# A change to a kernel

A Trainium2 kernel in raw Bass. Each change is traced through the code before it is run; then its result is given, and at the end why.

## The inputs

From the reference program:

~~~python
kernel_name = 'mk_metaformer_d1_conv_nhwc256_8ee2c2'
~~~

The reference program's inputs, by name, type and shape:

~~~text
x: float32 [4, 48, 48, 256]
L0_conv_sin: float32 [48, 48, 32]
L0_conv_cos: float32 [48, 48, 32]
L0_conv_mask: float32 [8, 2304, 2304]
L0_conv_Wq: float32 [256, 256]
L0_conv_bq: float32 [256]
L0_conv_Wk: float32 [256, 256]
L0_conv_bk: float32 [256]
L0_conv_Wv: float32 [256, 256]
L0_conv_bv: float32 [256]
L0_conv_dw_w: float32 [5, 5, 1, 256]
L0_conv_dw_b: float32 [256]
L0_conv_Wo: float32 [256, 256]
L0_conv_bo: float32 [256]
L0_ffn_W_gat: float32 [256, 16]
L0_ffn_att_src: float32 [4, 4]
L0_ffn_att_dst: float32 [4, 4]
L0_ffn_b_gat: float32 [16]
L0_ffn_ln_gamma: float32 [16]
L0_ffn_ln_beta: float32 [16]
L0_ffn_W1: float32 [4, 256, 512]
L0_ffn_b1: float32 [4, 512]
L0_ffn_W2: float32 [4, 512, 256]
L0_ffn_b2: float32 [4, 256]
L0_ffn_edge_index: int32 [2, 1048576]
~~~

## The kernel

This version passes the check below. Parts that the changes do not touch are left out, as marked.

~~~python
from contextlib import ExitStack
import numpy as np
import concourse.bass as bass
from concourse import mybir
F32 = mybir.dt.float32
F16 = mybir.dt.float16
BF16 = mybir.dt.bfloat16
I32 = mybir.dt.int32
I16 = mybir.dt.int16
U32 = mybir.dt.uint32
ALU = mybir.AluOpType
ACT = mybir.ActivationFunctionType
AX = mybir.AxisListType
REDUCE_MAX = bass.bass_isa.ReduceOp.max
B, H, W, C = 4, 48, 48, 256
NH, HD = 8, 32
N = H * W
M = B * N
P = 128
CC = C // P
TG = 3
GT = TG * P
GI = N // GT
NG = M // GT
GR = GT // W
PH, PW = H + 4, W + 4
VS = 3 * HD
V_SCALE = 64.0
P_SHIFT = 14 * float(np.log(2.0))
JM = N // P
NX, GF, GHD = 4, 512, 4
HF = GHD * NX
TR = HF + GHD
E = 1048576
EC = E // P
ET = 16
# ... lines 37 to 40 left out
FT = FG * P
# ... lines 42 to 47 left out
class Steps:
    def __init__(self, eng, sem, start=0):
        self.eng, self.sem, self.start, self.n = eng, sem, start, 0
    def __call__(self, ins, lag=0):
        self.mark(ins)
        if self.n > lag:
            self.eng.wait_ge(self.sem, self.start + self.n - lag)
# ... lines 55 to 57 left out
    def wait(self):
        self.eng.wait_ge(self.sem, self.start + self.n)
# ... lines 60 to 62 left out
    def sb(self, name, shape, dt=F32):
        return self.ctx.enter_context(self.nc.sbuf_tensor(f"{self.tag}_{name}", shape, dt))
    def ps(self, name, shape, dt=F32):
        return self.ctx.enter_context(self.nc.psum_tensor(f"{self.tag}_{name}", shape, dt))
    def sem(self, name):
        return self.ctx.enter_context(self.nc.semaphore(f"{self.tag}_{name}"))
def make_identity(pool, ident, sem):
    pool.memset(ident[:, :], 0.0).then_inc(sem, 1)
    pool.wait_ge(sem, 1)
    pool.affine_select(out=ident[:, :], in_=ident[:, :], compare_op=ALU.not_equal, fill=1.0,
                       base=0, pattern=[[-1, P]], channel_multiplier=1).then_inc(sem, 1)
def part_wait(eng, passed):
    eng.sem_inc(passed, 1)
# ... lines 76 to 83 left out
def reciprocal_root(dve, step, root, var, tmp, eps):
    step(dve.reciprocal(root[:, :], root[:, :]))
    step(dve.tensor_tensor(tmp[:, :], root[:, :], root[:, :], ALU.mult))
    step(dve.scalar_tensor_tensor(out=tmp[:, :], in0=var, scalar=eps, in1=tmp[:, :], op0=ALU.add, op1=ALU.mult))
    step(dve.tensor_scalar(tmp[:, :], tmp[:, :], -0.5, 1.5, ALU.mult, ALU.add))
    step(dve.tensor_tensor(root[:, :], root[:, :], tmp[:, :], ALU.mult))
def project_and_pack(nc, a, scr):
    BITS = EC.bit_length() - 1
    ctx = ExitStack()
    with ctx:
# ... lines 94 to 100 left out
        ident = s.sb("ident", [P, P])
# ... lines 102 to 105 left out
        cos = s.sb("cos", [P, N])
        sin = s.sb("sin", [P, N])
# ... lines 108 to 112 left out
        hi = [[s.sb(f"hi{i}{j}", [P, CC, GT], F16) for j in range(2)] for i in range(2)]
        lo = [[s.sb(f"lo{i}{j}", [P, CC, GT], F16) for j in range(2)] for i in range(2)]
        v_chan = [s.sb(f"v_chan{i}", [P, CC, GT]) for i in range(2)]
        v_tok = s.sb("v_tok", [P, TG, C])
        v_stack = [s.sb(f"v_stack{i}", [P, TG, NH, VS], F16) for i in range(2)]
# ... lines 118 to 122 left out
        before = s.sb("before", [P, EC], I16)
# ... lines 124 to 140 left out
        turn_done = s.sem("turn_done")
# ... lines 142 to 146 left out
        hi_ok = s.sem("hi_ok")
# ... lines 148 to 153 left out
        stored = [s.sem(f"stored{i}") for i in range(2)]
# ... lines 155 to 169 left out
        def _(sp):
            for par in range(2):
                sp.sem_inc(stored[par], 16)
            for i, n in enumerate(["Wq", "Wq_swap", "Wk", "Wk_swap", "Wv"]):
                sp.dma_start(w[i][:, :, :], a[n].rearrange("(k p) n -> p k n", p=P)).then_inc(const_in, 16)
            for i, n in enumerate(["bq", "bq_swap", "bk", "bk_swap", "bv"]):
                sp.dma_start(bias[:, i, :], a[n]).then_inc(const_in, 16)
            sp.dma_start(bv_row[:, :], a["bv_row"].to_broadcast([P, C])).then_inc(const_in, 16)
            for r in range(P // HD):
                sp.dma_start(cos[r * HD:(r + 1) * HD, :], a["cos"]).then_inc(const_in, 16)
                sp.dma_start(sin[r * HD:(r + 1) * HD, :], a["sin"]).then_inc(const_in, 16)
# ... lines 181 to 184 left out
            for b in range(B):
                sp.dma_start(scr["v_pad"].rearrange("(m p) b n -> b p m n", p=P)[b],
                             zeros[:, None, :].to_broadcast([P, CC, PH * PW])).then_inc(zeroed, 16)
            sp.wait_ge(zeroed, 1 + 16 * B)
            sp.wait_ge(ident_ok, 4)
            with sp.Fori(0, B) as b:
                with sp.Fori(0, GI // 2) as gp:
                    for par in range(2):
                        g = b * GI + gp * 2 + par
                        tok = g * GT
                        for i, name in enumerate(["q_parts", "k_parts"]):
                            dst = scr[name].rearrange("(m h) (s d) n -> s m h d n", m=CC, d=HD)
                            sp.wait_ge(parts_ok, 2 * g + i + 1)
                            for sl, part in enumerate([hi, hi, lo, lo] if i == 0 else [hi, lo, hi, lo]):
                                for m in range(CC):
                                    sp.dma_start(dst[sl, m, :, :, bass.ds(tok, GT)], part[i][par][:, m, :])\
                                        .then_inc(stored[par], 16)
                        sp.wait_ge(v_ok, g + 1)
                        dst = scr["v_pad"].rearrange("(m p) b (r w) -> m p b r w", p=P, w=PW)
                        for m in range(CC):
                            sp.dma_start(dst[m, :, b, bass.ds(gp * 2 * GR + par * GR + 2, GR), 2:2 + W],
                                           v_chan[par][:, m, :].rearrange("p (r w) -> p r w", w=W))\
                                .then_inc(stored[par], 16)
                        dst = scr["v_stack"].rearrange("b h p (g k) -> b g p h k", k=TG * VS)
                        for t in range(TG):
                            sp.dma_start(dst[b, gp * 2 + par, :, :, t * VS:(t + 1) * VS],
                                           v_stack[par][:, t, :, :]).then_inc(stored[par], 16)
            for par in range(2):
                sp.wait_ge(stored[par], 16 + 16 * STORES * NG // 2)
# ... lines 214 to 219 left out
        def _(pool):
            make_identity(pool, ident, ident_ok)
            for i in range(2):
                pool.memset(v_stack[i][:, :, :, 2 * HD:], 1.0).then_inc(ident_ok, 1)
            with pool.Fori(0, NG // 2) as i:
# ... lines 225 to 232 left out
        def _(pe):
# ... lines 234 to 237 left out
            with pe.Fori(0, NG // 2) as i:
                for par in range(2):
# ... lines 240 to 242 left out
                    for t in range(TG):
                        for m in range(CC):
                            last = pe.transpose(t_ps[:, m, t * P:(t + 1) * P], x_norm[par][:, t, m * P:(m + 1) * P],
                                                ident[:, :])
                    last.then_inc(turn_done, 1)
                    pe.wait_ge(turn_done, g + 1)
                    pe.sem_inc(norm_free, 1)
                    pe.wait_ge(xT_ok, 2 + 2 * g + 2)
                    for n in range(12):
# ... lines 252 to 256 left out
                        if n < 10:
                            wi, m = (n % 4, n // 4) if n < 8 else (4, n - 8)
                            for k in range(CC):
                                last = pe.matmul(o_ps[:, bank, :GT], w[wi][:, k, m * P:(m + 1) * P], xT[:, k, :],
                                                 start=(k == 0), stop=(k == CC - 1))
                        else:
                            for t in ([0, 1] if n == 10 else [2]):
                                for k in range(CC):
                                    last = pe.matmul(o_ps[:, bank, (t % 2) * C:(t % 2 + 1) * C],
                                                     xT[:, k, t * P:(t + 1) * P], w[4][:, k, :],
                                                     start=(k == 0), stop=(k == CC - 1))
                        last.then_inc(lin_done, 1)
        @block.scalar
        def _(act):
# ... lines 271 to 273 left out
            act.mul(bias[:, 2:4, :], bias[:, 2:4, :], HD ** -0.5).then_inc(act_const, 1)
# ... lines 275 to 277 left out
            with act.Fori(0, NG // 2) as i:
                for par in range(2):
# ... lines 280 to 282 left out
                    act.wait_ge(turn_done, g + 1)
                    for m in range(CC):
                        if m == 0:
                            act.wait_ge(lin_done, 12 + 12 * g)
                        act.activation(xT[:, m, :], t_ps[:, m, :GT], ACT.Identity).then_inc(xT_ok, 1)
                    for n in range(8):
# ... lines 289 to 292 left out
                        act.activation(lin[:, wi, m, :], o_ps[:, wi, :GT], ACT.Identity, bias=bias[:, wi, m:m + 1],
                                       scale=1.0 if wi < 2 else HD ** -0.5).then_inc(lin_taken, 1)
                    act.wait_ge(stored[par], 16 + 16 * STORES * i)
                    for m in range(CC):
                        act.wait_ge(lin_done, 12 + 12 * g + 9 + m)
                        act.activation(v_chan[par][:, m, :], o_ps[:, 4 + m, :GT], ACT.Identity,
                                       bias=bias[:, 4, m:m + 1]).then_inc(v_rows_taken, 1)
                    for n in range(2):
                        act.wait_ge(turned_ok, 2 * g + n + 1)
                        act.activation(hi[n][par][:, :, :], turned[n][:, :, :], ACT.Identity).then_inc(hi_ok, 1)
                    act.wait_ge(v_tok_ok, g + 1)
                    act.activation(v_stack[par][:, :, :, 0:HD], v_tok[:, :, :].rearrange("p t (h d) -> p t h d", d=HD),
                                   ACT.Identity, scale=V_SCALE).then_inc(v_hi_ok, 1)
        @block.vector
        def _(dve):
# ... lines 308 to 316 left out
            def normalise(g, i, par, started):
# ... lines 318 to 324 left out
                for t in range(TG):
                    last = dve.tensor_scalar(x_norm[par][:, t, :], x_in[par][:, t, :], mean_var[:, t, 0:1],
                                             rstd[:, t:t + 1], ALU.subtract, ALU.mult)
                last.then_inc(norm_ok, 1)
# ... lines 329 to 331 left out
            def edge_keys():
                dve.wait_ge(edge_in, 32)
                pack(dve.tensor_scalar(dropped[:, :], key[:, :], float(M), None, ALU.is_ge))
                pack(dve.tensor_tensor_scan(before[:, :], dropped[:, :], dropped[:, :], 0.0, ALU.add, ALU.max))
# ... lines 336 to 338 left out
                dve.tensor_scalar(kept[:, :], before[:, EC - 1:EC], -1.0, float(EC), ALU.mult, ALU.add).then_inc(kept_ok, 1)
# ... lines 340 to 351 left out
            for g in range(NG):
# ... lines 353 to 361 left out
                here = bass.ds(g % GI * GT, GT)
                dve.wait_ge(stored[par], 16 + 16 * STORES * i)
                for n in range(2):
# ... lines 365 to 367 left out
                    step(dve.tensor_tensor(turned[n][:, :, :], lin[:, 2 * n, :, :],
                                           cos[:, None, here].to_broadcast([P, CC, GT]), ALU.mult))
                    dve.tensor_tensor(turned[n][:, :, :], turned[n][:, :, :], tmp[:, :, :],
                                      ALU.add).then_inc(turned_ok, 1)
                    dve.wait_ge(turned_ok, 2 * g + n + 1)
                    dve.sem_inc(lin_free, 1)
                dve.wait_ge(lin_done, 12 + 12 * g + 12)
                dve.tensor_tensor(v_tok[:, 0:2, :], o_ps[:, 4, :].rearrange("p (t c) -> p t c", t=2),
                                  bv_row[:, None, :].to_broadcast([P, 2, C]), ALU.add).then_inc(v_rows_taken, 1)
                dve.tensor_tensor(v_tok[:, 2, :], o_ps[:, 5, 0:C], bv_row[:, :], ALU.add)\
                    .then_inc(v_rows_taken, 1)
                dve.wait_ge(v_rows_taken, 4 * g + 8)
                dve.sem_inc(v_tok_ok, 1)
                for n in range(2):
                    dve.wait_ge(hi_ok, 2 * g + n + 1)
                    dve.tensor_tensor(lo[n][par][:, :, :], turned[n][:, :, :], hi[n][par][:, :, :],
                                      ALU.subtract).then_inc(parts_ok, 1)
                dve.wait_ge(parts_ok, 2 * g + 2)
                dve.wait_ge(v_hi_ok, g + 1)
                for t in range(TG):
                    step(dve.scalar_tensor_tensor(
                        out=v_stack[par][:, t, :, HD:2 * HD],
                        in0=v_tok[:, t, :].rearrange("p (h d) -> p h d", d=HD), scalar=V_SCALE,
                        in1=v_stack[par][:, t, :, 0:HD], op0=ALU.mult, op1=ALU.subtract))
                dve.sem_inc(v_ok, 1)
            move(NG // 2 - 1)
            for bit in range(NG // 2, BITS):
                find_movers(bit)
                move(bit)
            pack(dve.memset(tail[:, :], 0))
            dve.wait_ge(most_ok, 1)
# ... lines 399 to 411 stand in the diff
        q_sb = [s.sb(f"q{b}", [P, GT], F16) for b in range(B)]
# ... lines 413 to 425 stand in the diff
        turn_ps = [s.ps(f"turn{i}", [P, 512]) for i in range(T_RING)]
        out_ps = s.ps("out_ps", [P, 512])
        ident_ok = s.sem("ident_ok")
        q_in = [s.sem(f"q_in{b}") for b in range(B)]
        k_in = [s.sem(f"k_in{b}") for b in range(B)]
        v_in = [s.sem(f"v_in{b}") for b in range(B)]
        mask_in = [s.sem(f"mask_in{t}") for t in range(TG)]
        score_done = s.sem("score_done")
        score_taken = s.sem("score_taken")
        max_ok = s.sem("max_ok")
        exp_ok = s.sem("exp_ok")
# ... lines 437 to 447 stand in the diff
            for b in range(B):
                if b == 3:
                    for t in range(TG):
                        if not first:
                            sp.wait_ge(score_taken, 2 + SPI * it - UC + 3 * t + 3)
                        sp.dma_start(mask[t][:, :], a["mask"].rearrange("h (g t p) m -> h g t p m", t=TG, p=P)[h, g, t])\
                            .then_inc(mask_in[t], 16)
                if not first:
                    sp.wait_ge(score_done, SPI * it - SPI + UC * b + UC)
                sp.dma_start(q_sb[b][:, :], scr["q_parts"][h, :, bass.ds(g * GT + b * N, GT)]).then_inc(q_in[b], 16)
                if new_head:
                    sp.dma_start(k_sb[b][:, :], scr["k_parts"][h, :, b * N:(b + 1) * N]).then_inc(k_in[b], 16)
            if new_head:
                for b in range(B):
                    if not first:
                        sp.wait_ge(av_done, PART_RING + JPI * it - JPI + JPU * (b + 1))
                    sp.dma_start(v_sb[b][:, :, :], scr["v_stack"][b, h].rearrange("p (j v) -> p j v", v=VS))\
                        .then_inc(v_in[b], 16)
        @block.sync
        def _(sp):
            loads(sp, 0, 0, True, True)
            with sp.Fori(1, GI) as g:
                loads(sp, 0, g, False, False)
            with sp.Fori(1, NH) as h:
                loads(sp, h, 0, True, False)
                with sp.Fori(1, GI) as g:
                    loads(sp, h, g, False, False)
# ... lines 475 to 493 stand in the diff
                b, c = k // UC, k % UC
                if not (static and it >= ITER):
                    t, part = c // 3, c % 3
                    if c == 0:
                        pe.wait_ge(q_in[b], it * 16 + 16)
                        pe.wait_ge(k_in[b], h * 16 + 16)
                    pe.wait_ge(score_taken, it * SPI + k + 1)
                    for c0, n in ((0, 512), (512, KC - 512)):
                        last = pe.matmul(score_ps[k % 2][:, c0:c0 + n], q_sb[b][:, t * P:(t + 1) * P],
                                         k_sb[b][:, part * KC + c0:part * KC + c0 + n], start=True, stop=True)
                    last.then_inc(score_done, 1)
                for jj in range(2):
                    j = 2 * (k - TURN_LAG) + jj
                    if not (static and not 0 <= it * JPI + j < ITER * JPI):
# ... lines 508 to 533 stand in the diff
            with pe.Fori(1, GI) as g:
                pe_steps(pe, 0, g, False, g, range(SPI))
            with pe.Fori(1, NH) as h:
                pe_steps(pe, h, 0, True, h * GI, range(SPI))
                with pe.Fori(1, GI) as g:
                    pe_steps(pe, h, g, False, h * GI + g, range(SPI))
            pe_steps(pe, NH, 0, True, ITER, DRAIN)
        def act_steps(act, it, ks):
            static = isinstance(it, int)
            for k in ks:
                e = k - EXP_LAG
                if not (static and not 0 <= it * SPI + e < ITER * SPI):
                    b, c = e // UC % B, e % UC
# ... lines 547 to 562 stand in the diff
                            ub = u % B
                            act.wait_ge(av_done, PART_RING + it * JPI + (u + 1) * JPU)
                            act.wait_ge(stored[ub % 2], 48 * (it * 2 + u // 2))
                            act.activation(out_sb[ub % 2][:, :], out_ps[:VS, :GT], ACT.Identity).then_inc(evac_ok, 1)
        @block.scalar
        def _(act):
            act_steps(act, 0, range(SPI))
            with act.Fori(1, ITER) as it:
                act_steps(act, it, range(SPI))
            act_steps(act, ITER, DRAIN)
        def dve_steps(dve, it, ks):
            static = isinstance(it, int)
            for k in ks:
                b, c = k // UC, k % UC
                if not (static and it >= ITER):
                    t, part = c // 3, c % 3
                    if b == 0 and part == 0:
                        dve.wait_ge(mask_in[t], it * 16 + 16)
# ... lines 581 to 587 stand in the diff
                    if part == 2:
                        dve.wait_ge(score_taken, 2 + it * SPI + k + 1)
                        part_wait(dve, passed)
                        dve.tensor_tensor_reduce(out=junk[:, :], in0=row_max[b % 2][:, t, :], in1=shift[:, :],
                                                 scale=-1.0, scalar=3e38, op0=ALU.add, op1=ALU.min,
# ... lines 593 to 599 stand in the diff
                                          hi[tj % PART_RING][:, :], ALU.subtract).then_inc(lo_ok, 1)
# ... lines 601 to 607 stand in the diff
            with dve.Fori(1, ITER) as it:
                dve_steps(dve, it, range(SPI))
            dve_steps(dve, ITER, DRAIN)
def mix_and_normalise(nc, a, scr):
    TAPS = 25
    PE_TAPS = list(range(13, TAPS))
    DVE_TAPS = list(range(13))
    WIN = (GR + 4) * PW
    NP = len(PE_TAPS)
    ctx = ExitStack()
    with ctx:
        s = Space(nc, ctx, "mix")
        att = [s.sb(f"att{i}", [P, 3, CC, GT]) for i in range(2)]
        denom = s.sb("denom", [P, NH * M // P])
        win = [s.sb(f"win{i}", [P, CC, WIN]) for i in range(2)]
        x_res = [s.sb(f"x_res{i}", [P, TG, C]) for i in range(2)]
        acc = s.sb("acc", [P, CC, GT])
        yT = [s.sb(f"yT{i}", [P, CC, GT]) for i in range(2)]
        x2 = [s.sb(f"x2{i}", [P, TG, C]) for i in range(2)]
        x_norm = s.sb("x_norm", [P, TG, C])
        tT = [s.sb(f"tT{i}", [P, CC, GT]) for i in range(2)]
        node = [s.sb(f"node{i}", [P, TG, HF + 2 * GHD]) for i in range(2)]
        prod = s.sb("prod", [P, 2, TG, HF])
        stats = s.sb("stats", [P, TG, 6])
        mean_var = s.sb("mean_var", [P, TG, 2])
        rstd = s.sb("rstd", [P, TG])
        newton = s.sb("newton", [P, TG])
        eps = s.sb("eps", [P, 1])
        ident = s.sb("ident", [P, P])
        diag = s.sb("diag", [P, CC, NP, P])
        taps = s.sb("taps", [P, CC, TAPS])
# ... lines 639 to 664 left out
        turn_done = s.sem("turn_done")
# ... lines 666 to 668 left out
        stored = [s.sem(f"stored{i}") for i in range(2)]
# ... lines 670 to 678 left out
        def _(sp):
# ... lines 680 to 687 left out
            sp.dma_start(denom[:, :], scr["att_sum"].rearrange("h (q n) -> (h q) n", q=P // NH)).then_inc(denom_in, 16)
# ... lines 689 to 691 left out
            def load(b, gi, g, par):
                for k in range(2):
                    sp.dma_start(att[par][:, k, :, :],
                                 scr["att"].rearrange("k (m p) n -> k p m n", p=P)[k, :, :, bass.ds(g * GT, GT)])\
                        .then_inc(in_ready[par], 16)
                for m in range(CC):
                    sp.dma_start(att[par][:, 2, m, :],
                                 scr["denom"].rearrange("(m h) n -> m h n", m=CC)[m, :, None, bass.ds(g * GT, GT)]
                                 .to_broadcast([P // HD, HD, GT])).then_inc(in_ready[par], 16)
                sp.dma_start(win[par][:, :, :],
                             scr["v_pad"].rearrange("(m p) b n -> b p m n", p=P)[b, :, :, bass.ds(gi * (GR * PW), WIN)])\
                    .then_inc(in_ready[par], 16)
            with sp.Fori(0, B) as b:
                with sp.Fori(0, GI // 2) as gp:
                    for par in range(2):
                        sp.wait_ge(in_free, b * GI + gp * 2 + par + 1)
                        load(b, gp * 2 + par, b * GI + gp * 2 + par, par)
# ... lines 709 to 711 left out
        def _(pool):
            make_identity(pool, ident, ident_ok)
            pool.wait_ge(const_in, 16 * NCONST)
            with pool.Fori(0, NG // 2) as i:
                for par in range(2):
# ... lines 717 to 720 left out
                    pool.tensor_tensor(x_res[par][:, :, :], x_res[par][:, :, :],
                                       bo_row[:, None, :].to_broadcast([P, TG, C]), ALU.add).then_inc(x_res_ok, 1)
        def pairs(eng, step, last):
            for par in range(2):
                step(par, 0, par, par == 0)
            with eng.Fori(1, NG // 2) as i:
                for par in range(2):
                    step(2 * i + par, i, par, False)
            last()
        @block.scalar
        def _(act):
            def turn(g, i, par):
                act.wait_ge(turn_done, g + 1)
                for m in range(CC):
                    act.activation(tT[par][:, m, :], t_ps[:, m, :GT], ACT.Identity).then_inc(tT_ok, 1)
                act.wait_ge(tT_ok, 2 * g + 2)
                act.dma_start(tT_v[:, :, bass.ds(g * GT, GT)], tT[par][:, :, :]).then_inc(stored[par], 16)
                act.wait_ge(node_ok, g + 1)
                act.dma_start(node_v[g], node[par][:, :, :]).then_inc(stored[par], 16)
            def one(g, i, par, first):
                act.wait_ge(x2_ok, g + 1)
                act.dma_start(x2_v[g], x2[par][:, :, :]).then_inc(stored[par], 16)
# ... lines 743 to 747 left out
            for par in range(2):
                act.wait_ge(stored[par], 48 * NG // 2)
        @block.tensor
        def _(pe):
            def conv(g, i, par):
                pe.wait_ge(in_ready[par], 80 * i + 80)
                for m in range(CC):
                    view = win[par][:, m, :].rearrange("p (r w) -> p r w", w=PW)
                    for n, q in enumerate(PE_TAPS):
                        last = pe.matmul(conv_ps[m][:, :GT], diag[:, m, n, :],
                                         view[:, q // 5:q // 5 + GR, q % 5:q % 5 + W],
                                         start=(n == 0), stop=(n == NP - 1))
                last.then_inc(conv_done, 1)
            def turn(g, par):
                pe.wait_ge(norm_ok, g + 1)
                for t in range(TG):
                    for m in range(CC):
                        last = pe.transpose(t_ps[:, m, t * P:(t + 1) * P], x_norm[:, t, m * P:(m + 1) * P], ident[:, :])
                last.then_inc(turn_done, 1)
                pe.wait_ge(tT_ok, 2 * g + 2)
                for t in range(TG):
                    for k in range(CC):
                        last = pe.matmul(h_ps[:, t, :], tT[par][:, k, t * P:(t + 1) * P], w_gat[:, k, :],
                                         start=(k == 0), stop=(k == CC - 1))
                last.then_inc(h_done, 1)
            def one(g, i, par, first):
# ... lines 774 to 776 left out
                for t in range(TG):
                    for k in range(CC):
                        last = pe.matmul(o_ps[:, t, :], yT[par][:, k, t * P:(t + 1) * P], wo[:, k, :],
                                         start=(k == 0), stop=(k == CC - 1))
                last.then_inc(o_done, 1)
# ... lines 782 to 789 left out
        def _(dve):
# ... lines 791 to 798 left out
            for m in range(CC):
                for n, q in enumerate(PE_TAPS):
                    last = dve.tensor_scalar(diag[:, m, n, :], ident[:, :], taps[:, m, q:q + 1], None, ALU.mult)
            last.then_inc(const_ok, 1)
            def mix(g, i, par):
                dve.wait_ge(in_ready[par], 80 * i + 80)
                step(dve.tensor_tensor(att[par][:, 0, :, :], att[par][:, 0, :, :], att[par][:, 1, :, :], ALU.add))
                step(dve.scalar_tensor_tensor(out=acc[:, :, :], in0=att[par][:, 0, :, :], scalar=1.0 / V_SCALE,
                                              in1=att[par][:, 2, :, :], op0=ALU.mult, op1=ALU.mult))
                for q in DVE_TAPS:
                    for m in range(CC):
                        view = win[par][:, m, :].rearrange("p (r w) -> p r w", w=PW)
                        sums = acc[:, m, :].rearrange("p (r w) -> p r w", w=W)
                        step(dve.scalar_tensor_tensor(out=sums, in0=view[:, q // 5:q // 5 + GR, q % 5:q % 5 + W],
                                                      scalar=taps[:, m, q:q + 1], in1=sums,
                                                      op0=ALU.mult, op1=ALU.add), lag=1)
                step.wait()
                dve.wait_ge(conv_done, g + 1)
                for m in range(CC):
                    dve.scalar_tensor_tensor(out=yT[par][:, m, :], in0=conv_ps[m][:, :GT], scalar=dw_b[:, m:m + 1],
                                             in1=acc[:, m, :], op0=ALU.add, op1=ALU.add).then_inc(yT_ok, 1)
                dve.wait_ge(yT_ok, 2 * g + 2)
                dve.sem_inc(in_free, 1)
            def features(g, par):
# ... lines 823 to 827 left out
                for k in range(2):
                    last = dve.tensor_reduce(node[par][:, :, HF + k * GHD:HF + (k + 1) * GHD],
                                             prod[:, k, :, :].rearrange("p t (h x) -> p t h x", x=NX), AX.X, ALU.add)
                last.then_inc(node_ok, 1)
# ... lines 832 to 835 left out
            def one(g, i, par, first):
# ... lines 837 to 839 left out
                if not (isinstance(i, int) and i == 0):
                    dve.wait_ge(stored[par], 48 * i)
                dve.tensor_tensor(x2[par][:, :, :], o_ps[:, 0:TG, :], x_res[par][:, :, :], ALU.add).then_inc(x2_ok, 1)
# ... lines 843 to 851 left out
                for t in range(TG):
                    last = dve.tensor_scalar(x_norm[:, t, :], x2[par][:, t, :], mean_var[:, t, 0:1],
                                             rstd[:, t:t + 1], ALU.subtract, ALU.mult)
                last.then_inc(norm_ok, 1)
# ... lines 856 to 860 left out
def aggregate(nc, a, scr):
# ... lines 862 to 866 left out
    AROWS = LO * TR
# ... lines 868 to 871 left out
    with ctx:
# ... lines 873 to 885 left out
        lo = s.sb("lo", [P, ET])
        hi = s.sb("hi", [P, ET])
# ... lines 888 to 893 left out
        part = [s.sb(f"part{i}", [P, ET, TR], F16) for i in range(3)]
        one_lo = s.sb("one_lo", [P, ET, LO], F16)
        spread = [[s.sb(f"spread{i}{k}", [P, ET, LO, TR], F16) for k in range(3)] for i in range(2)]
        one_hi = [s.sb(f"one_hi{i}", [P, HI], F16) for i in range(B_RING)]
        iota_i = s.sb("iota_i", [P, HI], I32)
        iota_hi = s.sb("iota_hi", [P, HI], F16)
        iota_f = s.sb("iota_f", [P, ET])
        zeros = s.sb("zeros", [P, 512], F16)
# ... lines 902 to 910 left out
        ident = s.sb("ident", [P, P])
# ... lines 912 to 955 left out
        evac_ok = s.sem("evac_ok")
# ... lines 957 to 962 left out
        stored = s.sem("stored")
        block = ctx.enter_context(nc.Block())
        def edge_loop(eng, body, group=None):
            most = eng.value_load(counts[0:1, 0:1], min_val=0, max_val=EC)
            with eng.Fori(0, NFG) as c:
                with eng.If(c * PAIR < most):
                    body(c, True)
                if group is not None:
                    with eng.If(c * PAIR >= most):
                        group(c)
            with eng.If(most > NFG * PAIR):
                with eng.Fori(0, OUTER) as o:
                    with eng.If((o * INNER + NFG) * PAIR < most):
                        with eng.Fori(0, INNER) as n:
                            with eng.If((o * INNER + n + NFG) * PAIR < most):
                                body(o * INNER + n + NFG, False)
        def by_range(eng, loop):
            eng.wait_ge(wide_ok, 1)
            is_wide = eng.value_load(wide[0:1, 0:1], min_val=0, max_val=1)
# ... lines 982 to 986 left out
        def _(sp):
            sp.dma_start(counts[:, :], scr["counts"]).then_inc(const_in, 16)
            sp.dma_start(nodes[:, :, :], scr["nodes"].rearrange("(t p) f -> p t f", p=P)).then_inc(const_in, 16)
            for dst, n in ((b_gat, "b_gat"), (gamma, "ln_gamma"), (beta, "ln_beta")):
                sp.dma_start(dst[:, :], a[n].to_broadcast([P, HF])).then_inc(const_in, 16)
# ... lines 992 to 1030 left out
            sp.dma_start(scr["gates"].rearrange("(t p) f -> p t f", p=P), gates[:, :, :]).then_inc(stored, 16)
            sp.wait_ge(stored, 16)
# ... lines 1033 to 1083 left out
        def _(pe):
# ... lines 1085 to 1092 left out
            def hide(g, e):
                if e == 0:
                    pe.wait_ge(t_in, 16 * g + 16)
                for c in range(FC):
                    for k in range(CC):
                        last = pe.matmul(h_ps[:, c, :FT], w1[:, k, e, c * P:(c + 1) * P], tT[:, k, :],
                                         start=(k == 0), stop=(k == CC - 1))
                    last.then_inc(h_done, 1)
            def output(g, e):
                pe.wait_ge(gelu_ok, (g * NX + e) * FC + FC)
                pe.wait_ge(y_taken, g * NX + e + 1)
                for t in range(FG):
                    for c in range(FC):
                        last = pe.matmul(y_ps[:, t, :], hidden[:, c, t * P:(t + 1) * P], w2[:, e, c, :],
                                         start=(c == 0), stop=(c == FC - 1))
                last.then_inc(y_done, 1)
# ... lines 1109 to 1112 left out
            def edges(parts, dt):
                def body(c, with_group):
                    for par in range(2):
                        pe.wait_ge(spread_ok, 2 * c + par + 1)
                        for t in range(ET):
                            pe.wait_ge(one_ok, (2 * c + par) * ET + t + 1)
                            for k in range(parts):
                                weights = spread[par][k][:, t, :, :].rearrange("p l f -> p (l f)")
                                for n in range(3):
                                    last = pe.matmul(acc[:AROWS, n, :], weights.bitcast(dt),
                                                     one_hi[t % B_RING][:, n * 512:(n + 1) * 512].bitcast(dt),
                                                     start=False, stop=False, skip_group_check=True)
                            last.then_inc(tile_done, 1)
# ... lines 1126 to 1131 left out
            for n in range(3):
                last = pe.matmul(acc[:AROWS, n, :], zeros[:, 0:AROWS], zeros[:, :], start=False, stop=True,
                                 skip_group_check=True)
            last.then_inc(acc_done, 1)
            pe.wait_ge(evac_ok, 1)
# ... lines 1137 to 1143 left out
        def _(dve):
# ... lines 1145 to 1203 left out
            def take_output(g, e):
                dve.wait_ge(y_stored[e % 2], 16 + 16 * (g * (NX // 2) + e // 2))
                dve.wait_ge(y_done, 1 + g * NX + e + 1)
                dve.tensor_tensor(y[e % 2][:, :, :], y_ps[:, :, :],
                                  b2_row[:, e, None, :].to_broadcast([P, FG, C]), ALU.add).then_inc(y_taken, 1)
            def process(n, i, par, parts, dt, g):
# ... lines 1210 to 1224 left out
                whole = val
                for k in range(parts - 1):
                    step(dve.tensor_copy(pieces[k], whole[:, :, :]))
                    last = k == parts - 2
                    step(dve.tensor_tensor(pieces[k + 1] if last else rest[:, :, :], whole[:, :, :], pieces[k],
                                           ALU.subtract))
                    whole = rest
# ... lines 1232 to 1265 left out
            dve.tensor_copy(acc_sb[:, :].rearrange("p (n c) -> p n c", n=3), acc[:AROWS, :, :]).then_inc(evac_ok, 1)
# ... lines 1267 to 1312 left out
def combine(nc, scr, out):
    RING = 4
    ctx = ExitStack()
    with ctx:
# ... lines 1317 to 1323 left out
        stored = [s.sem(f"stored{i}") for i in range(RING)]
# ... lines 1325 to 1330 left out
        def _(sp):
            sp.dma_start(gates[:, :, :], scr["gates"].rearrange("(t p) f -> p t f", p=P)).then_inc(gates_in, 16)
            for r in range(RING):
                sp.sem_inc(stored[r], 16)
            with sp.Fori(0, NFG // RING) as i:
                for r in range(RING):
                    sp.wait_ge(stored[r], 16 + 16 * i)
# ... lines 1338 to 1340 left out
        def _(act):
            with act.Fori(0, NFG // RING) as i:
                for r in range(RING):
                    act.wait_ge(total_ok, i * RING + r + 1)
                    act.dma_start(out_v[i * RING + r], total[r][:, :, :]).then_inc(stored[r], 16)
            for r in range(RING):
                act.wait_ge(stored[r], 16 + 16 * NFG // RING)
# ... lines 1348 to 1389 left out
def metaformer(nc, a, out):
# ... lines 1391 to 1398 left out
    scr = {n: nc.dram_tensor(f"scr_{n}", shape, dt, kind="Internal").ap() for n, (shape, dt) in shapes.items()}
# ... lines 1400 to 1417 left out
~~~

## The check

Each version is built for the chip and then run in the instruction-level simulator with its race detector on. The run must end, and the outputs must be finite and agree with the reference within bounds. A version can fail by a data race, a semaphore race, a deadlock, NaN or inf, wrong values, a read of memory that it has not written, or a refusal by the build. The simulator fills memory that was never written with NaN and refuses most reads of bytes that still belong to an earlier tile.

## Change 1, to the kernel above

~~~diff
--- before.py
+++ after.py
@@ -399,13 +399,14 @@
             pack(dve.tensor_copy(count[:, 0:1], most[:, :]))
             dve.tensor_copy(count[:, 1:2], kept[:, :]).then_inc(packed, 1)
 def attend(nc, a, scr):
+    WHOLE = (4, 10, 16)
     UC = 9
     KC = N // 3
-    EXP_LAG, TURN_LAG, AV_LAG = 3, 12, 3
+    EXP_LAG, TURN_LAG, AV_LAG = 4, 15, 4
     SPI = B * UC
     JPU, JPI = JM, B * JM
     ITER = NH * GI
-    T_RING, PART_RING = 3, 6
+    T_RING, PART_RING = 3, 9
     ctx = ExitStack()
     with ctx:
         s = Space(nc, ctx, "att")
@@ -413,13 +414,16 @@
         k_sb = [s.sb(f"k{b}", [P, N], F16) for b in range(B)]
         v_sb = [s.sb(f"v{b}", [P, JM, VS], F16) for b in range(B)]
         mask = [s.sb(f"mask{t}", [P, N]) for t in range(TG)]
-        prob = [s.sb(f"prob{i}", [P, TG, N]) for i in range(2)]
+        prob = [s.sb(f"prob{b}", [P, TG, N]) for b in range(B)]
         row_max = [s.sb(f"row_max{i}", [P, TG, 3]) for i in range(2)]
         neg_max = [s.sb(f"neg_max{i}", [P, TG]) for i in range(2)]
         shift = s.sb("shift", [P, 3])
         junk = s.sb("junk", [P, 3])
-        hi = [s.sb(f"hi{i}", [P, GT], F16) for i in range(PART_RING)]
-        lo = [s.sb(f"lo{i}", [P, GT], F16) for i in range(PART_RING)]
+        pair = [s.sb(f"pair{i}", [P, 2 * GT], F16) for i in range(PART_RING)]
+        hi = [p[:, 0:GT] for p in pair]
+        lo = [p[:, GT:] for p in pair]
+        whole = [p[:, :].bitcast(F32) for p in pair]
+        v_whole = [s.sb(f"v_whole{b}", [P, len(WHOLE), VS]) for b in range(B)]
         out_sb = [s.sb(f"out{i}", [VS, GT]) for i in range(2)]
         ident = s.sb("ident", [P, P])
         score_ps = [s.ps(f"score{i}", [P, 1024]) for i in range(2)]
@@ -437,11 +441,19 @@
         turn_done = s.sem("turn_done")
         hi_ok = s.sem("hi_ok")
         lo_ok = s.sem("lo_ok")
+        v_whole_ok = s.sem("v_whole_ok")
         av_done = s.sem("av_done")
         evac_ok = s.sem("evac_ok")
         stored = [s.sem(f"stored{i}") for i in range(2)]
         shift_ok = s.sem("shift_ok")
         passed = s.sem("passed")
+        def splits(j):
+            return j // JPU * (JPU - len(WHOLE)) + sum(1 for k in range(j % JPU) if k not in WHOLE)
+        def wait_chunk(eng, it, j):
+            if j % JPU in WHOLE:
+                eng.wait_ge(hi_ok, it * JPI + j + 1)
+            else:
+                eng.wait_ge(lo_ok, it * splits(JPI) + splits(j + 1))
         block = ctx.enter_context(nc.Block())
         def loads(sp, h, g, new_head, first):
             it = h * GI + g
@@ -475,19 +487,49 @@
         @block.gpsimd
         def _(pool):
             make_identity(pool, ident, ident_ok)
+            for b in range(B):
+                pool.memset(v_whole[b][:, :, HD:2 * HD], 0.0)
+                pool.memset(v_whole[b][:, :, 2 * HD:], 1.0)
+            def unit(h, g, b):
+                if isinstance(g, int):
+                    pool.wait_ge(v_in[b], h * 16 + 16)
+                    for i, j in enumerate(WHOLE):
+                        last = pool.tensor_tensor(v_whole[b][:, i, 0:HD], v_sb[b][:, j, 0:HD], v_sb[b][:, j, HD:2 * HD],
+                                                  ALU.add)
+                    last.then_inc(v_whole_ok, 1)
+                u = (h * GI + g) * B + b
+                pool.wait_ge(evac_ok, u + 1)
+                dst = scr["att"].rearrange("k (h d) n -> h k d n", d=HD)
+                for k in range(2):
+                    pool.dma_start(dst[h, k, :, bass.ds(g * GT + b * N, GT)],
+                                   out_sb[b % 2][k * HD:(k + 1) * HD, :]).then_inc(stored[b % 2], 16)
+                pool.dma_start(scr["att_sum"][bass.ds(h, 1), bass.ds(g * GT + b * N, GT)],
+                               out_sb[b % 2][2 * HD:2 * HD + 1, :]).then_inc(stored[b % 2], 16)
             with pool.Fori(0, NH) as h:
-                with pool.Fori(0, GI) as g:
+                for b in range(B):
+                    unit(h, 0, b)
+                with pool.Fori(1, GI) as g:
                     for b in range(B):
-                        u = (h * GI + g) * B + b
-                        pool.wait_ge(evac_ok, u + 1)
-                        dst = scr["att"].rearrange("k (h d) n -> h k d n", d=HD)
-                        for k in range(2):
-                            pool.dma_start(dst[h, k, :, bass.ds(g * GT + b * N, GT)],
-                                           out_sb[b % 2][k * HD:(k + 1) * HD, :]).then_inc(stored[b % 2], 16)
-                        pool.dma_start(scr["att_sum"][bass.ds(h, 1), bass.ds(g * GT + b * N, GT)],
-                                       out_sb[b % 2][2 * HD:2 * HD + 1, :]).then_inc(stored[b % 2], 16)
+                        unit(h, g, b)
             for i in range(2):
                 pool.wait_ge(stored[i], 48 * ITER * B // 2)
+        def multiply(pe, h, new_head, it, j):
+            ab, aj = j // JPU % B, j % JPU
+            if aj == 0:
+                pe.wait_ge(v_in[ab], h * 16 + (0 if new_head and j < 0 else 16))
+                if not (isinstance(it, int) and it * B + j // JPU == 0):
+                    pe.wait_ge(evac_ok, it * B + j // JPU)
+            wait_chunk(pe, it, j)
+            if aj in WHOLE:
+                if aj == WHOLE[0]:
+                    pe.wait_ge(v_whole_ok, h * B + (B if not new_head else ab + 1 if j >= 0 else ab + 1 - B))
+                last = pe.matmul(out_ps[:VS, :GT], v_whole[ab][:, WHOLE.index(aj), :],
+                                 whole[aj % PART_RING], start=(aj == 0), stop=(aj == JPU - 1))
+            else:
+                for part in (hi, lo):
+                    last = pe.matmul(out_ps[:VS, :GT], v_sb[ab][:, aj, :], part[aj % PART_RING],
+                                     start=(aj == 0 and part is hi), stop=(aj == JPU - 1 and part is lo))
+            last.then_inc(av_done, 1)
         def pe_steps(pe, h, g, new_head, it, ks):
             static = isinstance(it, int)
             for k in ks:
@@ -508,26 +550,21 @@
                         tb, tj = j // JPU % B, j % JPU
                         if tj == 0:
                             pe.wait_ge(exp_ok, it * SPI + (j // JPU) * UC + UC)
-                        pe.wait_ge(lo_ok, it * JPI + j + 1)
+                        if not (static and it * JPI + j < T_RING):
+                            wait_chunk(pe, it, j - T_RING)
                         for t in range(TG):
                             last = pe.transpose(turn_ps[tj % T_RING][:, t * P:(t + 1) * P],
-                                                prob[tb % 2][:, t, tj * P:(tj + 1) * P], ident[:, :])
+                                                prob[tb][:, t, tj * P:(tj + 1) * P], ident[:, :])
                         last.then_inc(turn_done, 1)
                     j -= AV_LAG
-                    if not (static and not 0 <= it * JPI + j < ITER * JPI):
-                        ab, aj = j // JPU % B, j % JPU
-                        if aj == 0:
-                            pe.wait_ge(v_in[ab], h * 16 + (0 if new_head and j < 0 else 16))
-                            pe.wait_ge(evac_ok, it * B + j // JPU)
-                        pe.wait_ge(lo_ok, T_RING + it * JPI + j + 1)
-                        for part in (hi, lo):
-                            last = pe.matmul(out_ps[:VS, :GT], v_sb[ab][:, aj, :], part[aj % PART_RING][:, :],
-                                             start=(aj == 0 and part is hi), stop=(aj == JPU - 1 and part is lo))
-                        last.then_inc(av_done, 1)
-        DRAIN = range(0, TURN_LAG + 2)
+                    if not (static and not 0 <= it * JPI + j < ITER * JPI) and j % JPU > 0:
+                        if j % JPU == 1:
+                            multiply(pe, h, new_head, it, j - 1)
+                        multiply(pe, h, new_head, it, j)
+        DRAIN = range(0, TURN_LAG + (AV_LAG + 1) // 2)
         @block.tensor
         def _(pe):
-            pe.sem_inc(turn_done, 2 * JPU)
+            pe.sem_inc(turn_done, JPI)
             pe.sem_inc(av_done, PART_RING)
             pe.wait_ge(ident_ok, 2)
             pe_steps(pe, 0, 0, True, 0, range(SPI))
@@ -547,16 +584,17 @@
                     t, part = c // 3, c % 3
                     if part == 0:
                         act.wait_ge(max_ok, it * B * TG + e // 3 + 1)
-                    span = prob[b % 2][:, t, part * KC:(part + 1) * KC]
+                    span = prob[b][:, t, part * KC:(part + 1) * KC]
                     act.activation(span, span, ACT.Exp, bias=neg_max[b % 2][:, t:t + 1]).then_inc(exp_ok, 1)
                 for jj in range(2):
                     j = 2 * (k - TURN_LAG) + jj
                     if not (static and not 0 <= it * JPI + j < ITER * JPI + AV_LAG):
                         tj = j % JPU
                         if not (static and not 0 <= it * JPI + j < ITER * JPI):
-                            act.wait_ge(turn_done, 2 * JPU + it * JPI + j + 1)
+                            act.wait_ge(turn_done, JPI + it * JPI + j + 1)
                             act.wait_ge(av_done, it * JPI + j + 1)
-                            act.activation(hi[tj % PART_RING][:, :], turn_ps[tj % T_RING][:, :GT], ACT.Identity)\
+                            part = (whole if tj in WHOLE else hi)[tj % PART_RING]
+                            act.activation(part[:, :], turn_ps[tj % T_RING][:, :GT], ACT.Identity)\
                                 .then_inc(hi_ok, 1)
                         if tj == AV_LAG - 1 and not (static and it * JPI + j < JPU):
                             u = j // JPU - 1
@@ -581,7 +619,7 @@
                     dve.wait_ge(score_done, it * SPI + k + 1)
                     dve.wait_ge(turn_done, it * JPI + b * JPU + (part + 1) * JPU // 3)
                     part_wait(dve, passed)
-                    dve.tensor_tensor_reduce(out=prob[b % 2][:, t, part * KC:(part + 1) * KC],
+                    dve.tensor_tensor_reduce(out=prob[b][:, t, part * KC:(part + 1) * KC],
                                              in0=score_ps[k % 2][:, :KC], in1=mask[t][:, part * KC:(part + 1) * KC],
                                              scale=1.0, scalar=-3e38, op0=ALU.add, op1=ALU.max,
                                              accum_out=row_max[b % 2][:, t, part:part + 1]).then_inc(score_taken, 1)
@@ -593,7 +631,7 @@
                                                  accum_out=neg_max[b % 2][:, t:t + 1]).then_inc(max_ok, 1)
                 for jj in range(2):
                     j = 2 * (k - TURN_LAG) + jj
-                    if not (static and not 0 <= it * JPI + j < ITER * JPI):
+                    if not (static and not 0 <= it * JPI + j < ITER * JPI) and j % JPU not in WHOLE:
                         tj = j % JPU
                         dve.wait_ge(hi_ok, it * JPI + j + 1)
                         dve.tensor_tensor(lo[tj % PART_RING][:, :], turn_ps[tj % T_RING][:, :GT],
@@ -601,7 +639,6 @@
         @block.vector
         def _(dve):
             dve.sem_inc(score_taken, 2)
-            dve.sem_inc(lo_ok, T_RING)
             dve.memset(shift[:, :], -P_SHIFT).then_inc(shift_ok, 1)
             dve.wait_ge(shift_ok, 1)
             dve_steps(dve, 0, range(SPI))
~~~

### Trace

1. Hunks in order.
 - Constants: `WHOLE = (4, 10, 16)`. EXP/TURN/AV lags become 4, 15, 4, and `PART_RING` becomes 9.
 - Buffers: `prob` has four buffers. `pair` is F16 `[P, 768]` with views `hi`, `lo` and `whole` (F32). `v_whole` is four of `[P, 3, 96]` F32.
 - New semaphore `v_whole_ok`, with helpers `splits` and `wait_chunk`.
 - Pool: memsets of `v_whole`, and `unit` with adds at g = 0, then the evac wait and the stores.
 - PE: `multiply` with waits on `v_in`, `evac_ok`, `v_whole_ok` and chunk waits. Chunk 0 is delayed to chunk 1. The preset of `turn_done` goes to `JPI`.
 - ACT: writes `whole` or `hi`.
 - DVE: skips WHOLE chunks; the `lo_ok` preset is gone.

2. Numbers. N = 48*48 = 2304 and GT = 384, so GI = 6, JPU = JM = 18, JPI = 72, SPI = 36, ITER = 48, KC = 768.

3. Space. `prob` 4*27648 = 110592; `mask` 27648; `k_sb` 18432; `v_sb` 13824; `pair` 9*1536 = 13824; `v_whole` 4608; `q_sb` 3072; `out_sb` 3072; `ident` 512. The sum is 195584 bytes plus a few hundred. The Trainium skill's SBUF page gives about 208 KiB usable, or 212992 bytes, so this fits by more than 16 KiB. PSUM is unchanged: 4 score banks, 3 turn banks and 1 out bank.

4. Values of the whole path. Are rows 0:32 and 32:64 of the output still correct? `v_whole` holds hi+lo in 0:HD, 0.0 in HD:2*HD and 1.0 above. The mix kernel adds `att[..., 0]` and `att[..., 1]`, so V*64 sits in the first half and zero in the second. Row 64 still takes the probability sum. The arithmetic holds. Both operands of this matmul are F32 and both of the split one are F16.

5. Ring of parts. Slot is `aj % 9`, and 18 is a multiple of 9, so slot and chunk number agree across units. ACT waits `av_done >= it*JPI + j + 1` with a preset of 9, so multiply j-9 is complete before slot reuse. A `whole` write covers both halves of the pair, and that multiply read both.

6. Turn ring. Transpose j into slot `tj % 3` needs chunk j-3 consumed. `wait_chunk(pe, it, j - T_RING)` waits `hi_ok` for whole chunks and `lo_ok` for split ones. `splits(18)` = 15 and `splits(72)` = 60. For j = -3 (aj 15), `splits(-2)` = -15 + 14 = -1: chunk 15 is followed in its unit by chunk 17 as the only later split, so the count is right.

7. `neg_max` has two buffers while the `turn_done` preset now allows a distance of four units. Can DVE overwrite `neg_max[0]` for b = 2 while ACT still reads it for b = 0? DVE writes it at k = 20. At k = 19 it waited `hi_ok` for j = 9, which ACT issued after exp e = 15. ACT is strict FIFO by the PSUM page of the Trainium skill, and unit 0 ends at e = 8. The lo waits cover it.

8. `prob[b]` reuse: the DVE wait `it*JPI + b*JPU + (part + 1)*JPU // 3` against a preset of 72 means chunks of the same b one iteration ago, 6 chunks per 768 columns. That matches the four buffers.

9. Now `v_whole_ok`. Pool, h = 0, executes `unit(h, 0, b)` for b = 0..3 in order. Each does: wait `v_in[b]`; three adds; `last.then_inc(v_whole_ok, 1)`; then `pool.wait_ge(evac_ok, u + 1)`. So the count goes 1, then evac of unit 0, 2, evac of unit 1, 3, evac of unit 2, 4. The fourth increment comes only after `evac_ok >= 3`.

10. PE, iteration it = 0, `new_head` True. Multiplies take j = 2(k-15)+jj-4. At k = 17, slot 5 gives j = 1, which also does j = 0. j = 4 waits `0*4 + ab + 1` = 1, which is met. j = 22 (unit 1) waits 2; evac of unit 0 has to come first. ACT evacuates unit 0 at slot 21, needing 18 multiplies. PE issues multiply 17 after transpose 21, and multiply 18 comes with slot 23. So no cycle there. The last step k = 35 has slots 40 and 41: j = 36 is held, then j = 37 runs 36 and 37. Unit 2 has two of its 18 chunks multiplied when the iteration ends.

11. PE, it = 1, through `pe_steps(pe, 0, g, False, g, range(SPI))`, so `new_head` is False and h = 0. k = 0: slots -30 and -29, multiplies -34 and -33 (aj 2, 3 of unit 2). k = 1: slot -28, multiply j = -32. `j // JPU` = -2, so ab = 2; `j % JPU` = 4 = `WHOLE[0]`. The wait is `h * B + (B if not new_head ...)` = 4.

12. Can `v_whole_ok` reach 4 here? Pool has put in the third increment and stands at `evac_ok >= 3` for unit 2. That evac is `act.wait_ge(av_done, PART_RING + it * JPI + (u + 1) * JPU)`; for unit 2 it needs 9 + 54 = 63, all chunks 36..53. PE has finished only through j = 39 and is blocked before j = 40, so `av_done` is 9 + 40 = 49. PE waits for Pool, Pool for ACT's evac, ACT for PE. No other engine increments `v_whole_ok`.

13. Could Pool have moved ahead on another schedule? Its stream is in order and the b = 3 add sits behind the b = 2 evac wait, so no timing changes the cycle. The `new_head` branch for h >= 1, at j = -32, gives `h*4 - 1`, which is harmless. Only the not-new-head branch at g = 1 asks for all four increments too early.

14. Remaining places. `v_whole[b]` rewriting on a new head follows `v_in[b]`, whose load waits `av_done` for that unit, so it is ordered. The drain has 17 steps: its last slots are 2*(16-15)+1 = 3, giving multiply j = -1, the final one, and the evac of the last unit at tj = 3. That is complete.

15. Weighing. Buffers, rings and values close. The wait for `v_whole_ok >= 4` during unit 2 of head 0 cannot be satisfied, certain on every schedule, and is met before any output is complete. The forecast is a hang in the second iteration of attention.

Verdict before the run: it deadlocks (chance of passing: 3 in 100).

### Result

The version deadlocked.

~~~text
DeadlockException: Deadlock detected!
simulate(): machine quiescent with 10 timeline(s) still parked — deadlock:
  Core 0: PL waits for ACT, ACT waits for PE, PE waits for PL.
  The program has branches, so an instruction said to be still to come may never run.
  Core 0: PL is stuck at I-14436 (FusedRegOps, just before kernel.py:504): att_evac_ok (Sem160) is 2 and must be >= 3. ACT I-6357 (Activation, kernel.py:604) would add 1, but comes 48 instructions after I-6248, where ACT is stuck; 5 more instructions would add to it.
  Core 0: ACT is stuck at I-6248 (RegisterAlu, just before kernel.py:597): att_turn_done (Sem155) is 117 and must be >= 118. PE I-3223 (Matmult, kernel.py:556) adds 1 on each pass of its loop, and PE is stuck in that loop at I-3253; 245 more instructions would add to it.
  Core 0: PE is stuck at I-3253 (Matmult, kernel.py:526): att_v_whole_ok (Sem158) is 3 and must be >= 4. PL I-2610 (TensorTensor, kernel.py:497) adds 1 on each pass of its loop, and PL is stuck in that loop at I-14436; 3 more instructions would add to it.
  Core 0: SP is stuck at I-14400 (FusedRegOps, just before kernel.py:469): att_score_done (Sem151) is 38 and must be >= 45. PE I-3215 (Matmult, kernel.py:544) adds 1 on each pass of its loop, and PE is stuck in that loop at I-3253; 107 more instructions would add to it.
  Core 0: DVE is stuck at I-7218 (TensorTensor, kernel.py:637): att_hi_ok (Sem156) is 45 and must be >= 46. ACT I-6223 
~~~

## Trying a fix

Step 12 found it. PE needs `att_v_whole_ok` 4 but has 3; PL needs `att_evac_ok` 3 but has 2; ACT needs `att_turn_done` 118 but has 117. Unit 2 needs only `h * B + ab + 1`; the `not new_head` branch must ask for that.

~~~diff
--- before.py
+++ after.py
@@ -523,5 +523,5 @@
             if aj in WHOLE:
                 if aj == WHOLE[0]:
-                    pe.wait_ge(v_whole_ok, h * B + (B if not new_head else ab + 1 if j >= 0 else ab + 1 - B))
+                    pe.wait_ge(v_whole_ok, h * B + (ab + 1 - B if new_head and j < 0 else ab + 1))
                 last = pe.matmul(out_ps[:VS, :GT], v_whole[ab][:, WHOLE.index(aj), :],
                                  whole[aj % PART_RING], start=(aj == 0), stop=(aj == JPU - 1))
~~~

At j = -32 PE now waits for 3, which Pool has already given, so unit 2 finishes, ACT evacuates it and Pool adds for b = 3. Each later increment follows an evacuation that needed the earlier ones, so the lower counts do not race. The main risk is a fault beyond the second iteration, at a head change or in the drain; the recounted `splits`, rings and evacuation counts close there. Chance of passing: 87 in 100.

The patched version passed the check.

The run confirms that attention now ends and the outputs agree; no chip ran it. The patch cures the fault: only the `not new_head` value changes, from `B` to `ab + 1`, so each batch's whole chunks still wait for that batch's adds, the preparation stays inside `unit`, and no overlap is given up. The `new_head` values are as before, and the one wait on `v_whole_ok` leaves no other place to mend.

## Why change 1 failed

The deciding rule comes from the code: in-order streams whose waits form a cycle can never go on. A consumer's count may include only increments that its producer reaches without that consumer's later work. Before the change Pool's loop only waited for evacuations and issued stores, and PE took V under `v_in` alone, so no count from Pool's loop stood in a PE wait. A chip would hang too, as the Trainium skill's hang guide lists unsatisfiable waits as a cause; not run.

The trace in hindsight. Steps 9 to 12 decided it and hold: the count asked at j = -32 included an add that Pool places behind unit 2's evacuation. The `turn_done` value fits step 11's slot -28, which is transpose 44.

Recounted, `av_done` 49 against 63, `splits(-2)` = -1, the 195584 bytes and the drain's last slot 3 hold.

The first result settles the deadlock. The patched version keeps the rings, buffers and `splits` logic, so steps 3 to 8 and the drain of step 14 closed soundly as far as the check reaches. Step 13's finding that only the not-new-head branch asked too early is borne out, since changing that value alone was enough.

To carry over. When per-batch preparation is placed in a loop that also waits for each batch's result, check every consumer wait on that preparation, above all those reached with a negative pipeline offset. A threshold for all batches must not be demanded before the result that releases the last preparation.
